# A change to a kernel

A Trainium2 kernel in raw Bass. Each change is traced through the code before it is run; then its result is given, and at the end why.

## The inputs

The reference program's inputs, by name, type and shape:

~~~text
x: float32 [8, 256, 256]
ctx_512: float32 [8, 120, 128]
L0_xattn_Wq: float32 [256, 256]
L0_xattn_bq: float32 [256]
L0_xattn_Wk: float32 [128, 256]
L0_xattn_bk: float32 [256]
L0_xattn_Wv: float32 [128, 256]
L0_xattn_bv: float32 [256]
L0_xattn_Wo: float32 [256, 256]
L0_xattn_bo: float32 [256]
L0_ffn_w_gate: float32 [1024, 256]
L0_ffn_w_up: float32 [1024, 256]
L0_ffn_w_down: float32 [256, 1024]
L1_xattn_ln1_g: float32 [256]
L1_xattn_ln1_b: float32 [256]
L1_xattn_ln2_g: float32 [256]
L1_xattn_ln2_b: float32 [256]
L1_xattn_a1_wq: float32 [16, 256, 32]
L1_xattn_a1_wk: float32 [16, 256, 32]
L1_xattn_a1_wv: float32 [16, 256, 32]
L1_xattn_a1_li1_w: float32 [512, 256]
L1_xattn_a1_li1_b: float32 [256]
L1_xattn_a1_lnx_g: float32 [256]
L1_xattn_a1_lnx_b: float32 [256]
L1_xattn_a1_lny_g: float32 [256]
L1_xattn_a1_lny_b: float32 [256]
L1_xattn_a1_ln3_g: float32 [256]
L1_xattn_a1_ln3_b: float32 [256]
L1_xattn_a1_li2_w: float32 [256, 1024]
L1_xattn_a1_li2_b: float32 [1024]
L1_xattn_a1_li3_w: float32 [1024, 256]
L1_xattn_a1_li3_b: float32 [256]
L1_xattn_a2_wq: float32 [16, 256, 32]
L1_xattn_a2_wk: float32 [16, 128, 32]
L1_xattn_a2_wv: float32 [16, 128, 32]
L1_xattn_a2_li1_w: float32 [512, 256]
L1_xattn_a2_li1_b: float32 [256]
L1_xattn_a2_lnx_g: float32 [256]
L1_xattn_a2_lnx_b: float32 [256]
L1_xattn_a2_lny_g: float32 [128]
L1_xattn_a2_lny_b: float32 [128]
L1_xattn_a2_ln3_g: float32 [256]
L1_xattn_a2_ln3_b: float32 [256]
L1_xattn_a2_li2_w: float32 [256, 1024]
L1_xattn_a2_li2_b: float32 [1024]
L1_xattn_a2_li3_w: float32 [1024, 256]
L1_xattn_a2_li3_b: float32 [256]
L1_ffn_W1: float32 [8, 256, 1024]
L1_ffn_W2: float32 [8, 1024, 256]
L1_ffn_Wg: float32 [256, 8]
L1_ffn_bg: float32 [8]
~~~

## The kernel

This version passes the check below. Parts that the changes do not touch are left out, as marked.

~~~python
from contextlib import ExitStack
import concourse.bass as bass
from concourse import mybir
F32 = mybir.dt.float32
BF16 = mybir.dt.bfloat16
F32R = mybir.dt.float32r
I32 = mybir.dt.int32
ALU = mybir.AluOpType
ACT = mybir.ActivationFunctionType
AX = mybir.AxisListType
P = 128
B, S, D = 8, 256, 256
# ... lines 13 to 18 left out
T = S // P
# ... lines 20 to 22 left out
TOKENS = B * S
NP = B // 2
PT_TILES = 2 * T
PS = 2 * S
# ... lines 27 to 35 left out
L0_UNITS, A1_UNITS, A2_UNITS = 2 * B, 4 * B, 2 * B
TOTAL_AT, ROUND_AT = 4, (6, 9, 12)
FIRST = {"L0": 0, "a1": L0_UNITS, "a2": L0_UNITS + A1_UNITS}
COUNT = {"L0": L0_UNITS, "a1": A1_UNITS, "a2": A2_UNITS}
def build(nc, ins, out):
    ctx = ExitStack()
    with ctx:
# ... lines 43 to 68 left out
        maxT = layer("maxT", [P, S], F32R)
# ... lines 70 to 76 left out
        r_a = layer("r_a", [P, 10432])
# ... lines 78 to 96 left out
        def view(region, at, shape, dt=F32):
# ... lines 98 to 134 left out
        PT_FIRST = view(r_a, 0, [4, 2 * S])
        PT_SECOND = {"L0": view(r_a, 6400, [4, 2 * S]), "a1": view(r_w, 3072, [4, 2 * S]), "a2": view(r_k, 0, [4, 2 * S])}
        PT_LATER = view(r_k, 0, [4, 2 * S])
        PM = view(r_a, 2048, [4, 2, P])
        MX = max_rows[:]
        OS = [view(r_a, 3328 + 1024 * k, [2, 2 * S]) for k in range(2)]
        TS = view(r_a, 5376, [2 * S])
        RT = [view(r_a, at, [2 * S]) for at in (5888, 2048)]
# ... lines 143 to 176 left out
        AM2, SC2, SU2 = 456, 458, 460
        def sa(at, n, rows=P):
            return small[0:rows, at:at + n]
        def li1_banks(p, a):
            return ps[:, 6:8, :] if a == "a2" and p == 1 else ps[:, 0:2, :]
        def q0_bank(p, m):
            return 2 + m if p + 1 < NP else (4, 7)[m]
        def last_rows(h):
            return ps[:, 4 + h, :].rearrange("p (m s) -> p m s", m=KC)
        def bank(h, b, n=1):
            return ps[:, 4 * h + b, :] if n == 1 else ps[:, 4 * h + b:4 * h + b + n, :]
        def row_bank(j, n=1):
            return ps[:, j, :] if n == 1 else ps[:, j:j + n, :]
        def key_bank(j, n=1):
# ... lines 191 to 198 stand in the diff
        FB = [view(r_a, 2 * INNER + D * k, [KC, P]) for k in range(2)]
        class Area:
            def __init__(self, region, at, end):
                self.region, self.at, self.end = region, at, end
            def take(self, words):
                self.at += words
                assert self.at <= self.end
                return self.region[:, self.at - words:self.at]
        area = Area(r_a, 2560, 3072)
        number = area.take(LATER * E).rearrange("p (u e) -> p u e", e=E)
        block_row, own_no = area.take(LATER), area.take(1)
        tile_row = area.take(TILES * LATER).rearrange("p (t b) -> p t b", t=TILES)
        area = Area(r_a, 6144, 6400)
        lane_no = area.take(P // 2).bitcast(BF16)
# ... lines 213 to 224 left out
                self.place, self.out_of = (wide_area.take(tiles * E).rearrange("p (t e) -> p t e", e=E) for _ in range(2))
                self.lanes = wide_area.take(tiles * P // 2).bitcast(BF16).rearrange("p (t l) -> p t l", t=tiles)
                self.counts = ps[:, 0 if first == 0 else 7, 0:(tiles + 1) * E]
                self.ids = ps[:, 1 if first == 0 else 7, 0:blocks]
        ps = ctx.enter_context(nc.psum_tensor("ps", [P, 8, 512], F32))
        area_w = Area(r_w, 0, 5120)
        ROUTES = [Route(0, EARLY, EARLY_TILES, area, Area(flat_max, 0, T * P), Area(r_a, 9472, 10432)),
                  Route(EARLY, LATER, TILES, area_w, area_w, area_w)]
        def first_weights(b):
            return (b + 2) % W1_BUFS
        NAMES = ["x_loaded0", "x_loaded1", "x_loaded2", "x_loaded3", "x0_half", "xh0_half", "ctx_loaded", "w0_loaded", "pv_loaded", "bv0_loaded", "bv_loaded",
                 "q_loaded0", "q_loaded1", "q_loaded2", "wo_loaded", "moe_loaded", "a1_loaded", "li_a1_loaded", "a2_loaded",
                 "ctx2_loaded", "li_a2_loaded", "x5_stored", "x5h_stored",
                 "const_ready", "masks_ready", "sel_ready", "pvT_done", "pv_ready", "bkm_ready", "vm_zeroed",
# ... lines 239 to 245 stand in the diff
                 "li1_done", "xb_ready", "yb_ready", "xh3_ready", "x3T_done", "ft3_ready", "xhq_ready", "xqT_done", "ftq_ready",
                 "r_done", "r_ready", "dn_done", "y_ready", "cxh_ready", "cyT_done", "cyT_ready", "d_lid_ready",
                 "x5_last_stored", "x5h_last_stored", "x5_half", "chosen", "x5_ready", "dn_half", "xh_half", "xT_half", "fq_half", "logits_done", "lg_ready", "x_pre_ready"]
        w2_loaded = ctx.enter_context(nc.semaphore("w2_loaded"))
        sem = {n: layer_sems.enter_context(nc.semaphore(n)) for n in NAMES}
        ENAMES = ["ids_ready", "counts_done", "route_chain", "slots_ready", "lanes_ready", "ids_done", "experts_known",
                  "xhatT_done", "feat_ready", "h_done", "gelu_done", "out_done", "z_ready"]
        es = {n: ctx.enter_context(nc.semaphore("e_" + n)) for n in ENAMES}
        w1_loaded = [ctx.enter_context(nc.semaphore(f"w1_loaded{k}")) for k in range(W1_BUFS)]
        rows_loaded = [ctx.enter_context(nc.semaphore(f"rows_loaded{k}")) for k in range(ROWS)]
        scattered = [ctx.enter_context(nc.semaphore(f"scattered{k}")) for k in range(2)]
        UNIT_OF, TOTAL = {}, L0_UNITS + A1_UNITS + A2_UNITS
        for a in ("L0", "a1", "a2"):
            per = COUNT[a] // B
            for i in range(COUNT[a]):
                UNIT_OF[FIRST[a] + i] = (a, i // per, i % per)
        def queries(n, j, x, t=None):
            a, b, m = UNIT_OF[n]
            q = (QT0 if a == "L0" else QT)[b // 2][32 * j:32 * j + 32]
            m = 2 * m + x if a == "a2" else m
            at = (b % 2) * S
            return q[:, m, at:at + S] if t is None else q[:, m, at + t * P:at + (t + 1) * P]
        def keys(n, j, x=None):
            a, b, m = UNIT_OF[n]
            if a == "L0":
                k = KM0[32 * j:32 * j + 32]
                return k[:, 2 * m:2 * m + 2, b, :] if x is None else k[:, 2 * m + x, b, :]
            if a == "a1":
                k = KT[b // 2][32 * j:32 * j + 32]
                at = (b % 2) * S
                return k[:, m, at:at + S] if x is None else k[:, m, at + (1 - x) * P:at + (2 - x) * P]
            return KT2[b // 2][32 * j:32 * j + 32, 2 * m + x, b % 2, :]
        def values(n, j, x):
            a, b, m = UNIT_OF[n]
            if a == "L0":
                return VM[0:KV, b, 4 * m + j, x, :]
            if a == "a1":
                return V1[b // 2][:, (b % 2) * T + 1 - x, (4 * m + j) * D1:(4 * m + j + 1) * D1]
            return V2[b][0:KV, (4 * (2 * m + x) + j) * D1:(4 * (2 * m + x) + j + 1) * D1]
        def attended_rows(n):
            a, b, m = UNIT_OF[n]
            q = slice((b % 2) * S, (b % 2 + 1) * S)
            if a == "a2":
                return QT[b // 2][:, 2 * m:2 * m + 2, q], OS[n % 2][:, 0, :].rearrange("p (x q) -> p x q", x=2), \
                    RT[n % 2].rearrange("p (x q) -> p x q", x=2)
            return (QT0 if a == "L0" else QT)[b // 2][:, m, q], OS[n % 2][:, 0, 0:S], RT[n % 2][:, 0:S]
        def weights_buf(n):
            a, b, m = UNIT_OF[n]
            if n % 2 == 0:
                return PT_FIRST
            return PT_LATER if a == "a1" and n - FIRST["a1"] > MOVED_AT else PT_SECOND[a]
        def nkeys(n):
            return P if UNIT_OF[n][0] == "a1" else KV
        def column(n, x):
            return slice(S * x, S * (x + 1)) if n is None or UNIT_OF[n][0] == "a1" else slice(PS_KV * x, PS_KV * (x + 1))
        with nc.Block() as block:
            @block.sync
            def _(sp):
# ... lines 304 to 313 left out
                for h, name in enumerate(("x0_half", "x_loaded0")):
                    load(name, X[0][:, 2 * h:2 * h + 2, :], x_rows[S * h:S * (h + 1), :].rearrange("(t q) n -> q t n", q=P))
# ... lines 316 to 344 left out
                sp.wait_ge(sem["pv_done"], FIRST["a1"] + MOVED_AT)
# ... lines 346 to 351 left out
                sp.wait_ge(sem["pv_done"], TOTAL)
# ... lines 353 to 388 left out
            def _(pool):
# ... lines 390 to 433 left out
                    pool.memset(half_ones[:, x, 16 * x:16 * x + 16], 1.0)
                pool.affine_select(out=strict[:], in_=strict[:], compare_op=ALU.is_gt, fill=0.0, base=0,
                                   pattern=[[1, P]], channel_multiplier=-1).then_inc(sem["const_ready"], 1)
                pool.wait_ge(sem["const_ready"], 3)
                pool.affine_select(out=own16[:], in_=own16[:], compare_op=ALU.is_gt, fill=0.0, base=16,
                                   pattern=[[16, 8]], channel_multiplier=-1)
                for x in range(2):
                    last = pool.affine_select(out=own_row[:, x, :], in_=own_row[:, x, :], compare_op=ALU.not_equal, fill=1.0,
                                              base=-2 * x - 1, pattern=[[-32, 4]], channel_multiplier=1)
                last.then_inc(sem["masks_ready"], 1)
                rstd(2)
                rstd(2)
                for p in range(1, NP):
                    rstd()
                pool.wait_ge(sem["bv_loaded"], 16 * (len(BC) - 1))
                def scaled(n, count):
                    pool.wait_ge(sem["rt_ready"], count)
                    dst, o, r = attended_rows(n)
                    pool.tensor_tensor(dst, o, r, ALU.mult).then_inc(sem["oT_ready"], 1)
                def past_maxima(a, i):
                    if i < COUNT[a]:
                        pool.wait_ge(sem["max_ready"], FIRST[a] + i + 1)
                for i in range(L0_UNITS):
                    if i == L0_UNITS - 1:
                        rstd()
                    scaled(i, i + 1)
# ... lines 460 to 466 stand in the diff
                rstd(twice=True)
                rstd()
                rstd()
                rstd(twice=True)
                rstd()
                rstd(twice=True)
                rstd()
                rstd(twice=True)
                rstd()
                def causal(n, h):
                    pool.wait_ge(sem["exp_done"], 2 * n + (1 if h == 1 else 2))
                    for x in range(2):
                        q0 = S * x + (1 - x) * P
                        ins_ = pool.affine_select(out=PM[:, 2 * h:2 * h + 2, x, :], in_=weights_buf(n)[:, 2 * h:2 * h + 2, q0:q0 + P],
                                                  compare_op=ALU.is_gt, fill=0.0, base=0, pattern=[[0, 2], [-1, P]],
                                                  channel_multiplier=1)
                        ins_.then_inc(sem["pm_ready"], 1)
# ... lines 484 to 486 left out
                n0 = FIRST["a1"]
                for i in range(A1_UNITS):
                    if i >= 1:
                        pool.wait_ge(sem["pv_done"], n0 + i)
                    causal(n0 + i, 1)
                    causal(n0 + i, 0)
                    if i % 2 == 1:
                        pool.wait_ge(sem["c_xh_ready"], i // 8 + 1)
                        past_maxima("a1", i + 2)
# ... lines 496 to 498 left out
                def y_plus(p):
                    pool.wait_ge(sem["xb_ready"], p + 1)
                    pool.wait_ge(sem["xh3_ready"], p + 1)
                    link(pool.tensor_tensor(Y[p], Y[p], XB["a1"][p % 2], ALU.add))
                    pool.tensor_tensor(Y[p], Y[p], bv("L1_xattn_a1_li3_b"), ALU.add).then_inc(sem["yb_ready"], 1)
                pool.wait_ge(sem["d_lid_ready"], 1)
                for i in range(NP + 1):
                    if i < NP:
                        rstd()
                        y_plus(i)
                    if i >= 1:
                        rstd(twice=True)
                        rstd()
                for t in range(TILES):
                    if t == TILES - 1:
# ... lines 514 to 520 stand in the diff
                    pool.tensor_tensor(x_all[:, t, :], x_all[:, t, :], bvec[:, BC.index("L1_xattn_a2_li3_b"), :], ALU.add
                                       ).then_inc(sem["x_pre_ready"], 1)
                for i in range(NP + 1):
                    if i < NP:
                        if i >= 1:
                            rstd()
                        pool.wait_ge(sem["xb_ready"], NP + i + 1)
                        pool.wait_ge(sem["xh3_ready"], NP + i + 1)
                        pool.wait_ge(sem["x_pre_ready"], PT_TILES * (i + 1))
                        pool.tensor_tensor(X[i], X[i], XB["a2"][i % 2], ALU.add).then_inc(sem["yb_ready"], 1)
                    if 1 <= i < NP:
                        rstd()
                    if i == 1:
                        for o, pattern, base, step in ((number, [[P, LATER], [0, E]], 0, 0), (block_row, [[P, LATER]], 0, 0),
                                                       (lane_no, [[1, P]], 0, 0), (own_no, [[0, 1]], 0, 1),
                                                       (tile_row, [[P, TILES], [0, LATER]], -PAD_ID, 0)):
                            pool.iota(o, pattern=pattern, base=base, channel_multiplier=step,
# ... lines 538 to 570 left out
            def _(dve):
                chain = norms = 0
                def step(ins_):
                    nonlocal chain
                    ins_.then_inc(sem["dve_chain"], 1)
                    chain += 1
                    dve.wait_ge(sem["dve_chain"], chain)
                def stats(src, rows=P, tiles=PT_TILES):
# ... lines 579 to 583 left out
                    step(ins_)
# ... lines 585 to 598 left out
                def gained_mean(tmp, src, k, n):
# ... lines 600 to 603 left out
                    step(ins_)
                def gained_root(tmp, dst, k, n):
# ... lines 606 to 609 left out
                    step(ins_)
# ... lines 611 to 620 left out
                step(dve.tensor_reduce(sel_col[:], own_row[:], AX.X, ALU.add))
# ... lines 622 to 653 left out
                def maxima(n):
# ... lines 655 to 657 left out
                    for done, j, count in ((2, 2, 2), (4, 0, 2)):
                        dve.wait_ge(sem["s_done"], 4 * n + done)
                        src = row_bank(j, count)
                        src = src.rearrange("p j (s k) -> p j s k", s=2) if pp == 1 else \
                            src[:, :, 0:4 * KV].rearrange("p j (s k) -> p j s k", s=4)
                        ins_ = dve.tensor_reduce(nm.rearrange("p (j s) -> p j s", j=4)[:, j:j + count, :], src, AX.X, ALU.max, negate=True)
                        if j == 2:
                            ins_.then_inc(sem["half_max"], 1)
                    dve.wait_ge(sem["half_max"], n + 1)
                    step(ins_)
                    nm = nm.rearrange("p (j t s) -> p t j s", t=T, j=4)
                    m = MX.rearrange("p t (j s e) -> p t j s e", j=4, e=2)
                    high, low = m[:, :, :, 0:pp, 0], m[:, :, :, 0:pp, 1]
                    step(dve.tensor_copy(high.bitcast(F32R), nm))
                    dve.tensor_tensor(low, nm, high, ALU.subtract).then_inc(sem["max_ready"], 1)
                def normalise(n):
# ... lines 674 to 681 stand in the diff
                        spread_reciprocals(n)
                def spread_reciprocals(n):
                    a = UNIT_OF[n][0]
                    w = 2 * S if a == "a2" else S
                    d = 16 if a == "L0" else 32
                    rec = sa(RS, w // d).rearrange("p (k o) -> p k o", o=1).to_broadcast([P, w // d, d])
                    if a == "a1":
                        step(dve.transpose(RT[0][:, 0:w], rec))
                    else:
                        if n >= 2:
                            dve.wait_ge(sem["oT_ready"], n - 1)
                        dve.transpose(RT[n % 2][:, 0:w], rec).then_inc(sem["rt_ready"], 1)
                def finish(n):
# ... lines 695 to 707 stand in the diff
                            dve.wait_ge(sem["wtot_done"], 1)
                            dve.tensor_scalar(mean_w[:], row_bank(0)[:, 0:3], 1.0 / (INNER * D), EPS, ALU.mult, ALU.max
# ... lines 710 to 726 stand in the diff
                        dve.wait_ge(sem["bv_loaded"], 16 * (len(BC) - 1))
                        for n1, n3 in (("a1_li1_b", "a1_li3_b"), ("a2_li1_b", "a2_li3_b")):
                            n1, n3 = (bvec[:, BC.index("L1_xattn_" + n), :] for n in (n1, n3))
                            ins_ = dve.tensor_tensor(n3, n3, n1, ALU.subtract)
                        ins_.then_inc(sem["d_lid_ready"], 1)
                    if i in ROUND_AT:
                        k = ROUND_AT.index(i)
                        dve.wait_ge(sem["scaled"], k + 1)
                        dve.tensor_scalar(raw[k], raw[k], MAGIC + 1.0, MAGIC - 1.0, ALU.min, ALU.max).then_inc(sem["rounded"], 1)
                def quant_scales(src, am, su, sc):
                    step(dve.tensor_reduce(am, src, AX.X, ALU.max, apply_absolute_value=True))
                    step(dve.tensor_scalar(su, am, EPS, 1.0 / 127.0, ALU.max, ALU.mult))
                    step(dve.reciprocal(sc, su))
                def attended_sum(p):
# ... lines 741 to 748 left out
                def front_apply(p, k):
                    step(apply(XHB, X[p], k))
# ... lines 751 to 754 left out
                def front_quant(p):
                    for t in range(PT_TILES):
                        ins_ = dve.tensor_scalar(XHB[:, t, :], XHB[:, t, :], sa(SC + t, 1), MAGIC, ALU.mult, ALU.add)
                    step(ins_)
# ... lines 759 to 794 left out
                attention("L0", rounding, front_first)
# ... lines 796 to 912 left out
                def context(i):
                    nonlocal norms, kc
                    if i in CTX_STATS:
# ... lines 916 to 922 left out
                        step(ins_)
# ... lines 924 to 954 left out
                def choose(p):
# ... lines 956 to 964 left out
                    step(dve.tensor_reduce(sa(LMX, PT_TILES), lg, AX.X, ALU.max))
                    step(dve.tensor_tensor(eq, lg, mx, ALU.is_lt))
                    step(dve.scalar_tensor_tensor(lg, eq, float(E), eb, ALU.mult, ALU.add))
                    step(dve.tensor_reduce(sa(IDX, PT_TILES), lg, AX.X, ALU.min))
# ... lines 969 to 1080 left out
            def _(act):
# ... lines 1082 to 1084 left out
                act.activation(view(r_q, 0, [4096]).rearrange("p (a n) -> p a n", n=P),
                               onesf[:].rearrange("p (o n) -> p o n", o=1).to_broadcast([P, 32, P]), ACT.Copy, scale=0.0
                               ).then_inc(sem["vm_zeroed"], 1)
                for p in range(NP):
                    act.wait_ge(sem["ctxT_done"], p + 1)
                    act.activation(CTT[:, PS_KV * p:PS_KV * (p + 1)], ps[:, 4, 0:PS_KV], ACT.Copy).then_inc(sem["ctxT_ready"], 1)
                    act.wait_ge(sem["xT_done"], p + 1)
                    act.activation(FTA[p % 2], ps[:, 0:2, :], ACT.Copy).then_inc(sem["ft_ready"], 1)
                    if p == 0:
                        act.wait_ge(sem["pvT_done"], 1)
                        act.activation(pvec[:], ps[:, 7, 0:ncol], ACT.Copy).then_inc(sem["pv_ready"], 1)
# ... lines 1096 to 1105 left out
                    for m in range(KC):
                        act.wait_ge(sem["q0_done"], KC * p + m + 1)
                        ins_ = act.activation(QT0[p][:, m, :], ps[:, q0_bank(p, m), :], ACT.Identity, bias=pv("L0_xattn_bq", m), scale=1.0)
                    ins_.then_inc(sem["q0_ready"], 1)
                def max_copy(n):
                    act.wait_ge(sem["maxT_done"], n + 1)
                    act.activation(maxT[:], max_bank()[:, 0:S], ACT.Copy).then_inc(sem["maxT_ready"], 1)
                def exponentials(n):
                    nk = nkeys(n)
                    scale = float(D0) ** -0.5 if UNIT_OF[n][0] == "L0" else float(D1) ** -0.5
                    for h in (1, 0):
                        act.wait_ge(sem[f"z_done{h}"], 2 * n + 2)
                        act.activation(weights_buf(n)[0:nk, 2 * h:2 * h + 2, :], key_bank(2 * h, 2)[0:nk], ACT.Exp, scale=scale
                                       ).then_inc(sem["exp_done"], 1)
# ... lines 1120 to 1131 stand in the diff
                            max_copy(FIRST[a] + i)
                            exponentials(FIRST[a] + i)
                        if i >= 1:
                            out_copy(FIRST[a] + i - 1)
                        between(i)
                def ternary(i):
                    if i < 3:
                        act.wait_ge(sem[f"q_loaded{i}"], 16)
                        act.activation(tern[i], raw[i], ACT.Abs, accum_out=asum[:, i:i + 1]).then_inc(sem["wsum_ready"], 1)
                    if i + 1 in ROUND_AT:
                        k = ROUND_AT.index(i + 1)
                        act.wait_ge(sem["scale_ready"], 1)
                        act.activation(raw[k], raw[k], ACT.Identity, bias=magic[:], scale=scale_w[:, k:k + 1]).then_inc(sem["scaled"], 1)
                    if i - 1 in ROUND_AT:
# ... lines 1146 to 1148 left out
                attention("L0", ternary)
                def weights_copy(k):
                    act.wait_ge(sem["ternT_done"], k + 1)
                    for i in range(KC):
                        rows = ps[:, TERN_BANK[k] + i, :].bitcast(BF16)
                        if k < 2:
                            ins_ = act.activation((wgT, wuT)[k][:, i, :], rows, ACT.Copy)
                        else:
                            ins_ = act.activation(wdT[:, :, i * P:(i + 1) * P], rows.rearrange("p (i o) -> p i o", i=HC), ACT.Copy)
                        ins_.then_inc(sem["ternT_ready"], 1)
                def input_copy(p):
                    act.wait_ge(sem["n1T_done"], p + 1)
                    act.activation(N1T, ps[:, 3 if p == 0 else 5, :].bitcast(BF16).rearrange("p (c s) -> p c s", c=KC), ACT.Copy
# ... lines 1162 to 1172 left out
                def whole_copy(p, i):
# ... lines 1174 to 1177 left out
                    act.activation(N2T[g % 2], ps[:, 5, :].bitcast(BF16).rearrange("p (c s) -> p c s", c=HC), ACT.Copy
# ... lines 1179 to 1189 left out
                def project_copy(p, k):
                    act.wait_ge(sem["c_done"], 12 * p + k + 1)
                    act.activation((QT, KT, V1)[k // 4][p][:, k % 4, :], ps[:, 6 + (12 * p + k) % 2, :], ACT.Copy).then_inc(sem["c_ready"], 1)
# ... lines 1193 to 1196 left out
                act.wait_ge(sem["oT_ready"], L0_UNITS)
# ... lines 1198 to 1329 left out
                def ff_inputs(p, at, a):
                    act.wait_ge(sem["x3T_done"], at + p + 1)
                    if p == 0:
                        act.wait_ge(sem["oT_ready"], FIRST[a] + COUNT[a])
# ... lines 1334 to 1343 left out
                def keys_copies(p):
                    for h in range(2):
                        src = piece_ready()
                        act.activation(KT2[p][:, 2 * h:2 * h + 2, :, :],
                                       src[:, 0:2 * PS_KV].rearrange("p (m b k) -> p m b k", m=2, b=2), ACT.Copy
                                       ).then_inc(sem["r_ready"], 1)
                def values_copies(p):
                    for b in range(2):
                        src = piece_ready()
                        act.activation(V2[2 * p + b][0:KV, :], src[0:KV, :], ACT.Copy).then_inc(sem["r_ready"], 1)
# ... lines 1354 to 1357 left out
                for i in range(1, NP + 2):
# ... lines 1359 to 1366 left out
                    if i >= 2:
                        for m in range(4):
                            src = piece_ready()
                            act.activation(QT[i - 2][:, m, :], src, ACT.Copy).then_inc(sem["r_ready"], 1)
# ... lines 1371 to 1377 left out
                for i in range(1, NP + 1):
                    ff_inputs(i - 1, NP, "a2")
                    hidden("a2", range(HC if i < NP else 3))
                    if i >= 2:
                        act.wait_ge(sem["xqT_done"], NP + i - 1)
                        act.activation(FTQ, ps[:, 2:4, :], ACT.Copy).then_inc(sem["ftq_ready"], 1)
                hidden("a2", range(3, HC))
                table(ACT.Gelu_apprx_tanh)
                def features(b):
# ... lines 1387 to 1389 left out
                    act.activation(FB[b % 2].rearrange("p c s -> p (c s)"), ps[:, 6, 0:KC * P], ACT.Copy
# ... lines 1391 to 1398 left out
                def last_copy(h):
# ... lines 1400 to 1402 left out
                    act.activation(FTQ[:, :, S * h:S * (h + 1)], last_rows(h), ACT.Copy).then_inc(sem["fq_half"], 1)
# ... lines 1404 to 1414 left out
            def _(pe):
# ... lines 1416 to 1463 left out
                def scores_of(n, strips, t):
                    a = UNIT_OF[n][0]
                    for j in strips:
                        o = row_bank(j)
                        if a == "a2":
                            for x in range(2):
                                at = 2 * KV * t + KV * x
                                ins_ = pe.matmul(o[:, at:at + KV], queries(n, j, x, t), keys(n, j, x), start=True, stop=True,
                                                 tile_position=(32 * j, 0))
                        else:
                            ins_ = pe.matmul(o[:, column(n, t)], queries(n, j, 0, t), keys(n, j), start=True, stop=True,
                                             tile_position=(32 * j, 0))
                        if t == 1:
                            ins_.then_inc(sem["s_done"], 1)
                def scores(n):
# ... lines 1479 to 1492 stand in the diff
                def max_transposes(n):
                    pe.wait_ge(sem["max_ready"], n + 1)
                    if n > FIRST[UNIT_OF[n][0]]:
                        pe.wait_ge(sem["exp_done"], 2 * (n - 1) + 1)
                    for t in range(T):
                        ins_ = pe.transpose(max_bank()[:, t * P:(t + 1) * P], MX[:, t, :], ident[:])
                    ins_.then_inc(sem["maxT_done"], 1)
                def key_scores(n, strips, x):
                    nk = nkeys(n)
                    for j in strips:
                        pe.matmul(key_bank(j)[0:nk, column(None, x)], keys(n, j, x), queries(n, j, x), start=(x == 0), stop=False,
                                  tile_position=(32 * j, 0))
                def shifts(n):
                    nk = nkeys(n)
                    for x in range(2):
                        for j in (2, 3, 0, 1):
                            ins_ = pe.matmul(key_bank(j)[0:nk, column(None, x)],
                                             sel[32 * j:32 * j + 32, 0 if UNIT_OF[n][0] == "a1" else x, 0:nk],
# ... lines 1511 to 1513 left out
                def keys_and_shifts(n):
                    if n > FIRST[UNIT_OF[n][0]]:
                        pe.wait_ge(sem["exp_done"], 2 * n)
                    key_scores(n, (0, 1), 0)
                    pe.wait_ge(sem["maxT_ready"], n + 1)
                    key_scores(n, (2, 3), 0)
                    key_scores(n, (2, 3, 0, 1), 1)
                    shifts(n)
                def weights_total():
                    pe.wait_ge(sem["wsum_ready"], 3)
                    pe.matmul(row_bank(0)[:, 0:3], onesf[:], asum[:], start=True, stop=True).then_inc(sem["wtot_done"], 1)
                    pe.wait_ge(sem["wtot_used"], 1)
                def weights_of(n, j, x):
                    return weights_buf(n)[0:nkeys(n), j, S * x:S * (x + 1)]
# ... lines 1528 to 1578 stand in the diff
                    for n in range(n0 - 1, n1):
                        if n + 1 < n1:
                            max_transposes(n + 1)
                        if n + 1 == TOTAL_AT:
                            weights_total()
                        if n + 2 < n1:
                            scores(n + 2)
                        if n == n0 - 1:
                            banks_free()
                        if n + 1 < n1:
                            keys_and_shifts(n + 1)
                        if n == n1 - 1:
                            following()
                        if n >= n0:
                            sums_and_values(n)
                def project_rows(o, src, w, chunks, tiles=range(PT_TILES)):
                    for t in tiles:
                        for c in range(chunks):
                            ins_ = pe.matmul(o[:, t // 2, (t % 2) * D:(t % 2 + 1) * D], src[:, c, t * P:(t + 1) * P], w[:, c, :],
                                             start=(c == 0), stop=(c == chunks - 1))
                    return ins_
                def output(p):
                    if p == 0:
                        pe.wait_ge(sem["wo_loaded"], 16)
                    elif p == 1:
                        pe.wait_ge(sem["wo_used"], 1)
                    else:
                        pe.wait_ge(sem["ternT_ready"], 6)
                    pe.wait_ge(sem["oT_ready"], 4 * p + 4)
# ... lines 1608 to 1613 stand in the diff
                        pe.wait_ge(sem["ternT_ready"], 2)
                    o = ps[:, 3 if p == 0 else 5, :].bitcast(BF16)
                    for m in range(KC):
                        for t in range(PT_TILES):
                            ins_ = pe.transpose(o[:, m * PS + t * P:m * PS + (t + 1) * P], N1[:, t, m * P:(m + 1) * P], identb[:])
                    ins_.then_inc(sem["n1T_done"], 1)
                def gate_up(p, i, j):
                    g = PT_TILES * p + i
                    if i == 0 and j == 0:
                        pe.wait_ge(sem["n1T_ready"], p + 1)
                    if g >= 1:
                        pe.wait_ge(sem["hh_done"], 2 * g + j - 1)
                    for k, w in enumerate((wgT, wuT)):
                        for c in range(KC):
                            ins_ = pe.matmul(bank(0, 2 * j + k), N1T[:, c, i * P:(i + 1) * P], w[:, c, j * 512:(j + 1) * 512],
# ... lines 1629 to 1680 left out
                attention("L0", first_banks_free, lambda: output(0))
# ... lines 1682 to 1696 left out
                        pe.wait_ge(sem["c_fty_ready"], p + 1)
                    if n >= 2:
                        pe.wait_ge(sem["c_ready"], n - 1)
                    for c in range(KC):
                        if k < 8:
                            w, x = (W1["wq"], FTX) if k < 4 else (W1["wk"], FTY)
                            ins_ = pe.matmul(o, w[:, c, m * P:(m + 1) * P], x[:, c, :], start=(c == 0), stop=(c == KC - 1))
                        else:
                            ins_ = pe.matmul(o, FTY[:, c, m * P:(m + 1) * P], W1["wv"][:, c, :], start=(c == 0), stop=(c == KC - 1))
                    ins_.then_inc(sem["c_done"], 1)
                ternary_transposes(0)
                output(1)
                ternary_transposes(1)
                input_transposes(0)
# ... lines 1711 to 1716 stand in the diff
                gate_up(0, 1, 1)
                output(2)
                gate_up(0, 2, 0)
                gate_up(0, 2, 1)
                hidden_transposes(0, 0)
                down(0, 0)
                gate_up(0, 3, 0)
                hidden_transposes(0, 1)
                gate_up(0, 3, 1)
                hidden_transposes(0, 2)
                down(0, 1)
                input_transposes(1)
                gate_up(1, 0, 0)
                gate_up(1, 0, 1)
# ... lines 1731 to 1831 left out
                scores(FIRST["a1"])
# ... lines 1833 to 1844 left out
                    if pieces >= 2:
                        pe.wait_ge(sem["r_ready"], pieces - 1)
                    pieces += 1
                    return ps[:, 4 + (pieces - 1) % 2, :]
                def attended(p, a, tiles=range(PT_TILES)):
                    at = 0 if a == "a1" else NP
                    per = COUNT[a] // NP
                    if at + p >= 1 and not (a == "a2" and p == 1):
                        pe.wait_ge(sem["xb_ready"], at + p)
                    pe.wait_ge(sem["oT_ready"], FIRST[a] + per * (p + 1))
                    ins_ = project_rows(li1_banks(p, a), QT[p], LI[a]["li1"], HD // P, tiles)
                    if tiles[-1] == PT_TILES - 1:
                        ins_.then_inc(sem["li1_done"], 1)
                def ff_transposes(p, a):
# ... lines 1859 to 1864 stand in the diff
                    for m in ms:
                        o = piece()
                        for c in range(KC):
                            ins_ = pe.matmul(o, LI[a]["li2"][:, c, m * P:(m + 1) * P], FT3[:, c, :], start=(c == 0), stop=(c == KC - 1))
                        ins_.then_inc(sem["r_done"], 1)
                def ff_down(p, a, tiles=range(PT_TILES)):
                    if tiles[0] == 0:
                        if p >= 1:
                            pe.wait_ge(sem["y_ready" if a == "a1" else "x5_ready"], p)
                        elif a == "a2":
                            pe.wait_ge(sem["xb_ready"], NP + 2)
                    pe.wait_ge(sem["r_ready"], hidden_at[a, p])
                    ins_ = project_rows(ps[:, 6:8, :], HT, LI[a]["li3"], HC, tiles)
                    if tiles[-1] == PT_TILES - 1:
# ... lines 1879 to 1910 left out
                for i in range(1, NP + 2):
# ... lines 1912 to 1925 left out
                    if i >= 2:
                        pe.wait_ge(sem["ftq_ready"], i - 1)
                        if i == NP + 1:
                            pe.wait_ge(sem["xb_ready"], NP)
                            pe.wait_ge(sem["r_ready"], pieces)
                            scores(FIRST["a2"])
# ... lines 1932 to 2040 left out
                ff_down(NP - 1, "a2", range(0, 2)).then_inc(sem["dn_half"], 1)
# ... lines 2042 to 2072 left out
def kernel(**inputs):
# ... lines 2074 to 2083 left out
    out = nc.dram_tensor("out_0", (B, S, D), F32, kind="ExternalOutput").ap()
# ... lines 2085 to 2087 left out
~~~

## The check

Each version is built for the chip and then run in the instruction-level simulator with its race detector on. The run must end, and the outputs must be finite and agree with the reference within bounds. A version can fail by a data race, a semaphore race, a deadlock, NaN or inf, wrong values, a read of memory that it has not written, or a refusal by the build. The simulator fills memory that was never written with NaN and refuses most reads of bytes that still belong to an earlier tile.

## Change 1, to the kernel above

~~~diff
--- before.py
+++ after.py
@@ -191,8 +191,14 @@
             return ps[:, 4 + j, :] if n == 1 else ps[:, 4 + j:4 + j + n, :]
         def max_bank():
             return key_bank(2)
-        def out_bank(n, x):
-            return row_bank(2 + x if UNIT_OF[n][0] == "a2" else 2).rearrange("p (k q) -> p k q", k=2)
+        def out_width(n):
+            return 2 * S if UNIT_OF[n][0] == "a2" else S
+        def values_bank(n, x):
+            at = S * x if UNIT_OF[n][0] == "a2" else 0
+            return row_bank(2)[:, at:at + S]
+        def sums_bank(n, x):
+            at = S * x if UNIT_OF[n][0] == "a2" else 0
+            return row_bank(3)[:, at:at + S]
         flat_bvec = bvec[:].rearrange("p k n -> p (k n)")
         RB = [flat_bvec[:, 2 * D * k:2 * D * (k + 1)] for k in range(4)] + [view(r_a, 6400 + 2 * D * k, [2 * D]) for k in range(4)]
         HB = [view(r_a, INNER * k, [HC, P]) for k in range(2)]
@@ -239,7 +245,7 @@
                  "dve_chain", "pool_chain", "var_ready", "rstd_ready",
                  "ctxT_done", "ctxT_ready", "kv0_done", "km_ready", "vm_ready", "xh_ready", "xT_done", "ft_ready", "q0_done", "q0_ready",
                  "wsum_ready", "wtot_done", "wtot_used", "scale_ready", "scaled", "rounded", "tern_ready", "ternT_done", "ternT_ready",
-                 "s_done", "half_max", "max_ready", "maxT_done", "maxT_ready", "z_done0", "z_done1", "exp_done", "pm_ready", "pv_half", "pv_done", "os_half", "os_ready", "rt_ready", "oT_ready",
+                 "s_done", "half_max", "max_ready", "maxT_done", "maxT_ready", "z_done0", "z_done1", "exp_done", "pm_ready", "pv_done", "sums_read", "os_ready", "rt_ready", "oT_ready",
                  "xbo_ready", "wo_done", "wo_used", "n1_ready", "n1T_done", "n1T_ready", "gu_done", "silu_done", "hh_done",
                  "hq_ready", "n2_ready", "n2T_done", "n2T_ready", "dn0_done", "x3_ready",
                  "c_xh_ready", "c_xT_done", "c_ftx_ready", "c_fty_ready", "c_done", "c_ready", "y_li1_ready",
@@ -460,7 +466,7 @@
                     if i in (3, 7, 11, 13):
                         p = (3, 7, 11, 13).index(i)
                         pool.wait_ge(sem["xh_ready"], p + 1)
-                        past_maxima("L0", i + 4)
+                        past_maxima("L0", i + 3)
                         pool.tensor_tensor(X[p], X[p], bv("L0_xattn_bo"), ALU.add).then_inc(sem["xbo_ready"], 1)
                 rstd()
                 rstd()
@@ -514,7 +520,7 @@
                         rstd()
                     scaled(FIRST["a2"] + t, L0_UNITS + t + 1)
                     pool.wait_ge(sem["xhq_ready"], t // PT_TILES + 1)
-                    past_maxima("a2", t + 4)
+                    past_maxima("a2", t + 3)
                     add_li1(t, "a2")
                     pool.wait_ge(sem["y_li1_ready"], TILES + t + 1)
                     link(pool.tensor_tensor(x_all[:, t, :], x_all[:, t, :], y_all[:, t, :], ALU.add))
@@ -674,8 +680,9 @@
                     a = UNIT_OF[n][0]
                     w = 2 * S if a == "a2" else S
                     d = 16 if a == "L0" else 32
-                    dve.wait_ge(sem["os_ready"], n + 1)
-                    step(dve.transpose(TS[:, 0:w], OS[n % 2][:, 1, 0:w]))
+                    dve.wait_ge(sem["pv_done"], n + 1)
+                    dve.transpose(TS[:, 0:w], row_bank(3)[:, 0:w]).then_inc(sem["sums_read"], 1)
+                    dve.wait_ge(sem["sums_read"], n + 1)
                     rec = sa(RS, w // d)
                     step(dve.reciprocal(rec, TS[:, 0:w].rearrange("p (k d) -> p k d", d=d)[:, :, 0]))
                     if a != "a2":
@@ -695,13 +702,14 @@
                     a = UNIT_OF[n][0]
                     if a == "a1":
                         dst, o, _ = attended_rows(n)
+                        dve.wait_ge(sem["os_ready"], n + 1)
                         dve.tensor_tensor(dst, o, RT[0][:, 0:S], ALU.mult).then_inc(sem["oT_ready"], 1)
                     if a == "a2":
                         spread_reciprocals(n)
                         dve.wait_ge(sem["rt_ready"], L0_UNITS + n - FIRST["a2"] + 1)
                 def attention(a, between, following):
                     count = COUNT[a]
-                    for i in range(count + (4 if a == "a1" else 3)):
+                    for i in range(count + 2):
                         if i < count:
                             maxima(FIRST[a] + i)
                         if FIRST[a] + i == TOTAL_AT:
@@ -710,17 +718,12 @@
                                               ).then_inc(sem["wtot_used"], 1)
                             dve.wait_ge(sem["wtot_used"], 1)
                             dve.reciprocal(scale_w[:], mean_w[:]).then_inc(sem["scale_ready"], 1)
-                        if a == "a1" and i >= 4:
-                            finish(FIRST[a] + i - 4)
-                        if a == "a1" and i <= count:
-                            between(i)
-                        if 3 <= i < count + 3:
-                            normalise(FIRST[a] + i - 3)
-                            if a == "a2":
-                                finish(FIRST[a] + i - 3)
-                        if i == count + 1:
+                        if i >= 2:
+                            normalise(FIRST[a] + i - 2)
+                            finish(FIRST[a] + i - 2)
+                        if i == count:
                             following()
-                        if a != "a1" and i <= count:
+                        if i <= count:
                             between(i)
                 def rounding(i):
                     if i == 0:
@@ -1120,12 +1123,9 @@
                 def out_copy(n):
                     if n >= 2:
                         act.wait_ge(sem["oT_ready"], n - 1)
-                    if UNIT_OF[n][0] == "a2":
-                        act.wait_ge(sem["pv_half"], n - FIRST["a2"] + 1)
-                        act.activation(OS[n % 2][:, :, 0:S], out_bank(n, 0), ACT.Copy).then_inc(sem["os_half"], 1)
-                    x = 1 if UNIT_OF[n][0] == "a2" else 0
+                    w = out_width(n)
                     act.wait_ge(sem["pv_done"], n + 1)
-                    act.activation(OS[n % 2][:, :, S * x:S * (x + 1)], out_bank(n, x), ACT.Copy).then_inc(sem["os_ready"], 1)
+                    act.activation(OS[n % 2][:, 0, 0:w], row_bank(2)[:, 0:w], ACT.Copy).then_inc(sem["os_ready"], 1)
                 def attention(a, between):
                     for i in range(COUNT[a] + 1):
                         if i < COUNT[a]:
@@ -1479,14 +1479,10 @@
                     a = UNIT_OF[n][0]
                     scores_of(n, (0, 1), 0)
                     if n >= FIRST[a] + 3:
-                        if a == "a2":
-                            pe.wait_ge(sem["os_half"], n - 2 - FIRST[a])
-                            scores_of(n, (2,), 0)
-                            pe.wait_ge(sem["os_ready"], n - 2)
-                            scores_of(n, (3,), 0)
-                        else:
-                            pe.wait_ge(sem["os_ready"], n - 2)
-                            scores_of(n, (2, 3), 0)
+                        pe.wait_ge(sem["os_ready"], n - 2)
+                        scores_of(n, (2,), 0)
+                        pe.wait_ge(sem["sums_read"], n - 2)
+                        scores_of(n, (3,), 0)
                     else:
                         scores_of(n, (2, 3), 0)
                     scores_of(n, (2, 3, 0, 1), 1)
@@ -1528,51 +1524,38 @@
                 def sum_of(n, j, x):
                     a = UNIT_OF[n][0]
                     ones = half_ones[0:KV, x, :] if a == "L0" else onesf[0:nkeys(n), 0:32]
-                    pe.matmul(out_bank(n, x)[32 * j:32 * j + 32, 1, :], ones, weights_of(n, j, x),
+                    pe.matmul(sums_bank(n, x)[32 * j:32 * j + 32, :], ones, weights_of(n, j, x),
                               start=(a == "a2" or x == 0), stop=(a == "a2" or x == 1), tile_position=(0, 32 * j))
                 def causal_of(n, j, x, q0):
                     masked = q0 == P * (1 - x)
                     p = PM[:, j, x, :] if masked else weights_of(n, j, x)[:, q0:q0 + P]
-                    return pe.matmul(out_bank(n, x)[32 * j:32 * j + 32, 0, q0:q0 + P], values(n, j, x), p, start=(x == 0),
+                    return pe.matmul(values_bank(n, x)[32 * j:32 * j + 32, q0:q0 + P], values(n, j, x), p, start=(x == 0),
                                      stop=masked, tile_position=(0, 32 * j))
                 def weighted(n, j, x):
                     a = UNIT_OF[n][0]
-                    return pe.matmul(out_bank(n, x)[32 * j:32 * j + 32, 0, :], values(n, j, x), weights_of(n, j, x),
+                    return pe.matmul(values_bank(n, x)[32 * j:32 * j + 32, :], values(n, j, x), weights_of(n, j, x),
                                      start=(a == "a2" or x == 0), stop=(a == "a2" or x == 1), tile_position=(0, 32 * j))
                 def sums_and_values(n):
                     a = UNIT_OF[n][0]
                     pe.wait_ge(sem["exp_done"], 2 * n + 2)
                     if n + 2 < FIRST[a] + COUNT[a]:
                         pe.wait_ge(sem["half_max"], n + 3)
-                    if a == "a2":
-                        for x in range(2):
-                            if n > FIRST[a]:
-                                if x == 0:
-                                    pe.wait_ge(sem["os_half"], n - FIRST[a])
-                                else:
-                                    pe.wait_ge(sem["os_ready"], n)
-                            for j in range(4):
-                                sum_of(n, j, x)
+                    if n > FIRST[a]:
+                        pe.wait_ge(sem["os_ready"], n)
+                        pe.wait_ge(sem["sums_read"], n)
+                    for x in range(2):
+                        for j in range(4):
+                            sum_of(n, j, x)
+                    if a == "a1":
+                        pe.wait_ge(sem["pm_ready"], 4 * (n - FIRST[a] + 1))
+                    for x in range(2):
+                        if a == "a1":
+                            for q0 in (P, 0)[x:]:
+                                for j in range(4):
+                                    ins_ = causal_of(n, j, x, q0)
+                        else:
                             for j in range(4):
                                 ins_ = weighted(n, j, x)
-                            if x == 0:
-                                ins_.then_inc(sem["pv_half"], 1)
-                    else:
-                        if n > FIRST[a]:
-                            pe.wait_ge(sem["os_ready"], n)
-                        for x in range(2):
-                            for j in range(4):
-                                sum_of(n, j, x)
-                        if a == "a1":
-                            pe.wait_ge(sem["pm_ready"], 4 * (n - FIRST[a] + 1))
-                        for x in range(2):
-                            if a == "a1":
-                                for q0 in (P, 0)[x:]:
-                                    for j in range(4):
-                                        ins_ = causal_of(n, j, x, q0)
-                            else:
-                                for j in range(4):
-                                    ins_ = weighted(n, j, x)
                     ins_.then_inc(sem["pv_done"], 1)
                 def attention(a, banks_free, following):
                     n0, n1 = FIRST[a], FIRST[a] + COUNT[a]
@@ -1608,6 +1591,8 @@
                     project_rows(wo_banks(p), QT0[p], wo0, KC).then_inc(sem["wo_done"], 1)
                 def input_transposes(p):
                     pe.wait_ge(sem["n1_ready"], p + 1)
+                    if p == 0:
+                        pe.wait_ge(sem["sums_read"], L0_UNITS)
                     if p >= 1:
                         pe.wait_ge(sem["n2T_ready"], PT_TILES * p - 1)
                     else:
@@ -1711,6 +1696,7 @@
                 pe.wait_ge(sem["wo_used"], 2)
                 gate_up(0, 0, 0)
                 pe.wait_ge(sem["os_ready"], L0_UNITS)
+                pe.wait_ge(sem["sums_read"], L0_UNITS)
                 gate_up(0, 0, 1)
                 ternary_transposes(2)
                 gate_up(0, 1, 0)
@@ -1859,6 +1845,7 @@
                     pe.wait_ge(sem["xh3_ready"], (0 if a == "a1" else NP) + p + 1)
                     if p == 0:
                         pe.wait_ge(sem["os_ready"], FIRST[a] + COUNT[a])
+                        pe.wait_ge(sem["sums_read"], FIRST[a] + COUNT[a])
                     transpose_rows(ps[:, 2:4, :], XH3[a]).then_inc(sem["x3T_done"], 1)
                 def up(p, a, ms=range(HC)):
                     pe.wait_ge(sem["ft3_ready"], (0 if a == "a1" else NP) + p + 1)
~~~

### Trace

1. The diff, hunk by hunk.
 - Helpers: `out_bank` goes. `values_bank` is PSUM bank 2 and `sums_bank` is bank 3, each at column `S*x` for a2 and 0 otherwise. `out_width` is 512 for a2 and 256 otherwise.
 - Names: `pv_half` and `os_half` go, `sums_read` arrives.
 - Pool: `past_maxima` arguments go from i+4 to i+3 in L0, and t+4 to t+3 in a2.
 - `normalise`: waits `pv_done` in place of `os_ready`, and transposes `row_bank(3)` straight into TS.
 - `finish` for a1: gains a wait on `os_ready`.
 - DVE `attention`: count+2 trips, normalise and finish two units behind, `following` at i == count.
 - ACT `out_copy`: one copy of bank 2 into `OS[n % 2][:, 0, 0:w]`.
 - PE `scores`: strip 2 waits `os_ready`, strip 3 waits `sums_read`.
 - PE `sums_and_values`: one path for all layers.
 - PE `input_transposes`, the a-layer start of the gate matmuls and `ff_transposes`: extra `sums_read` waits.

2. Bank geometry. For a2, x=0 uses columns 0:256 and x=1 uses 256:512 of banks 2 and 3, exactly 512 fp32, one 2 KiB bank. The view `values_bank(n, x)[32*j:32*j+32, :]` is [32, 256], matching the moving operand. `causal_of` uses columns q0:q0+128 within 256. The copy of `row_bank(2)[:, 0:w]` is 256 or 512 wide into OS of the same width, and `attended_rows` reads plane 0 as (x q), the same layout. Shapes hold.

3. Does a start flag destroy a partial sum? The Trainium skill's PSUM page says a first matmul clears the bits of the bank in the quadrants it writes. In L0, per quadrant j, bank 3 gets x=0 with start and x=1 without, and bank 2 likewise. In a2 every matmul is start and stop, and nothing accumulates; data of the other half stays. In a1, bank 2 sees x=0,q0=128 start; x=0,q0=0 start; x=1,q0=0 accumulating onto bits just set. Sound.

4. PE writes against the reads of banks 2 and 3. `scores(n)` for n ≥ FIRST+3 waits `os_ready` ≥ n-2 and `sums_read` ≥ n-2, so unit n-3 has been read from both. For n=FIRST+2 it is issued before `sums_and_values(FIRST)`. `sums_and_values(n)` waits `os_ready` ≥ n, `sums_read` ≥ n and `half_max` ≥ n+3, so unit n-1 is read and the scores of n+2 in strips 2 and 3 are consumed. ACT reads bank 2 while DVE reads bank 3, which are different banks. No conflict there.

5. Could DVE and PE lock up? Take k=5 in L0. `scores(5)` is issued at PE trip n=3 and needs `sums_read` ≥ 3, that is `normalise(2)`, at DVE trip i=4 after `maxima(4)`. `normalise(2)` needs `pv_done` 3, from PE trip n=2, earlier. `maxima(4)` needs `scores(4)`, also issued at n=2. `maxima(5)` follows at i=5. At the first trips, `sums_and_values(0)` waits `half_max` ≥ 3, which is `maxima(2)` at i=2 before `normalise(0)`. At the end, `sums_and_values(15)` needs `sums_read` 15, from `normalise(14)` at i=16, with no half_max wait. No cycle.

6. Pool pacing. After `scaled(3)` Pool waits `max_ready` ≥ 7, `maxima(6)`, at DVE trip 6. DVE's `normalise(4)` at trip 6 comes after it and waits `oT_ready` ≥ 3, already met. At i=13 the argument is 16, not below COUNT, so no wait. `following` at i=16 follows `normalise(14)`; Pool's `rstd()` before `scaled(15)` stands in the same relation to `normalise(15)` at i=17. Closed as far as printed; the body of `front_first` is left out.

7. DVE same-engine hazards. The TS transpose increments `sums_read` and DVE waits n+1 before the reciprocal reads TS. The reciprocal is a `step`. `RT[n % 2]` reuse is guarded by `oT_ready` ≥ n-1 outside a1. Closed.

8. The removed wait needs its own look: `normalise` used to run `dve.wait_ge(sem["os_ready"], n + 1)`. Which readers of OS leaned on it? Three exist: DVE `finish` in a1, and Pool `scaled` in L0 and a2.
 - a1: `finish` now has `dve.wait_ge(sem["os_ready"], n + 1)` before the multiply. Ordered.
 - L0: Pool `scaled(n, count)` has one wait, `pool.wait_ge(sem["rt_ready"], count)`, then reads `o` = `OS[n % 2][:, 0, 0:S]`. That function is not in the diff.

9. Does `rt_ready` still imply `os_ready` n+1? Unit 0: `pv_done` reaches 1. ACT then copies bank 2 into OS[0] and raises `os_ready` to 1. In parallel DVE passes `pv_done` ≥ 1, transposes bank 3, takes the reciprocal, transposes into RT[0] and raises `rt_ready` to 1. Pool passes and reads OS[0]. Nothing on that chain has seen ACT's copy.

10. Is there an indirect path? DVE has done `maxima(2)` by then, needing `scores(2)`, which waits for no `os_ready` (2 < 3). For a middle unit n=8, `maxima(10)` needs `scores(10)`, which waits `os_ready` ≥ 8: units through 7. `sums_and_values(8)` waits `os_ready` ≥ 8, again unit 7. Pool's `past_maxima("L0", 10)` after i=7 is `maxima(10)`, the same bound. `out_copy(8)`, which makes `os_ready` 9, is one beyond every path. The last unit 15: `sums_and_values(15)` waits `os_ready` ≥ 15, unit 14. The late PE wait on `os_ready` L0_UNITS does not reach `scaled(15)`.

11. a2 is the same: `finish` calls `spread_reciprocals`, waits `rt_ready` only, and Pool's `scaled(FIRST["a2"] + t, L0_UNITS + t + 1)` reads both halves of OS plane 0 without `os_ready`.

12. Other new reads. Bank 3 is later used by `input_transposes(0)`, the second gate matmul and `ff_transposes`, all with `sums_read` waits. `wo_banks` and `TERN_BANK` are left out, so their banks are not judged.

13. Weighing. The geometry, accumulation and PE ordering are expected to hold. ACT's write of OS and Pool's read of OS have no order from unit 0 of L0 on, in every schedule. Stale or NaN values could follow depending on timing, but the race detector should report the unordered pair first.

Verdict before the run: it fails with a data race (chance of passing: 4 in 100).

### Result

The version failed with a data race.

~~~text
RaceCondition: Single-core race (core 0)
READ(r_a) without proper synchronization with prior op WRITE(r_a) which is Activation instruction #42, but this READ is only synchronized with Activation instructions through #39.
Prior Instruction I-3850 : ACT Activation wait:S[pv_done]>=1 out=[dt.float32@r_a_set+3328:[[10432, 128], [1, 256]]] in=[dt.float32@ps_set+1024:[[4096, 128], [1, 256]], 0, 1, 0] func=ActivationFunctionType.Copy  update:S[os_ready]++1
Current Instruction I-549 :  PL TensorTensor wait:S[rt_ready]>=1 out=[dt.float32@r_v_set:[[8192, 128], [1, 256]]] in=[dt.float32@r_a_set+3328:[[10432, 128], [1, 256]], dt.float32@r_a_set+5888:[[10432, 128], [1, 256]]] op=AluOpType.mult  update:S[oT_ready]++1
~~~

## Trying a fix

Steps 8 to 11 found it: Activation #42 is `out_copy(0)`, writing `r_a` at 3328, which is `OS[0]`; the Pool multiply I-549 waits only `rt_ready` >= 1 and is ordered through #39. Waiting for `os_ready` >= `n + 1` in `scaled` covers L0 and a2.

~~~diff
--- before.py
+++ after.py
@@ -455,4 +455,5 @@
                 def scaled(n, count):
                     pool.wait_ge(sem["rt_ready"], count)
+                    pool.wait_ge(sem["os_ready"], n + 1)
                     dst, o, r = attended_rows(n)
                     pool.tensor_tensor(dst, o, r, ALU.mult).then_inc(sem["oT_ready"], 1)
~~~

`os_ready` rises once per unit in all three layers, so `n + 1` is exact for both callers. `out_copy(n)` needs only `oT_ready` >= `n - 1`, which comes from unit n-2, so the wait closes no printed cycle. What remains is the a1 order, where `between` now follows `normalise`, and the users of bank 3 in left-out lines; either may hide a second fault. A pass is more likely than not. Chance of passing: 72 in 100.

The patched version passed the check.

The pass confirms that the missing order on `OS` was the fault; the patched version was not run on a chip. The patch cures it, gives up no part of the change and needs no second place, since `finish` has its own wait for a1. The forecast says `out_copy(n)` "needs only `oT_ready`"; it also waits `pv_done` ≥ `n + 1`, which closes no cycle either.

## Why change 1 failed

The Trainium skill's overview says that engines have their own instruction streams and synchronise only through semaphores. Before the change, `normalise` waited for `os_ready`, so `rt_ready` also implied ACT's copy. After it, one `pv_done` starts two independent chains, and Pool joined only DVE's. A chip could therefore multiply unwritten or stale attended values (not run); ACT even places `exponentials(1)` ahead of `out_copy(0)`.

The trace in hindsight. The forecast before the run was right, and by the real cause. Steps 8 to 10 decided it, and they hold. Step 1 misplaces one wait: the gate matmuls' new `sums_read` wait is on `L0_UNITS`, before `gate_up(0, 0, 1)`, which follows L0 and is not the start of an a layer. The verdict does not rest on it. Step 11's second place, in a2, is closed in the patched version by the same added line. The pass settles, for the simulator, steps 5 and 6 (no deadlock) and step 12's unseen `wo_banks` and `TERN_BANK`. Step 6 rested partly on the left-out `front_first`, and step 10's remark on unit 15 on left-out lines too.

To carry over. When a wait is removed, replaced or moved, check whether another engine relied on it through a later semaphore, here Pool through `rt_ready`. Every consumer of the buffer on another engine must still be ordered after its writer, by a wait of its own or through a semaphore whose chain includes the write.
